# A change to a kernel

A Trainium2 kernel in raw Bass. Each change is traced through the code before it is run; then its result is given, and at the end why.

## The inputs

From the reference program:

~~~python
kernel_name = 'mk_gnn_preln_d1_gnn_r32_a49891'
_drawn_inputs = setup_inputs
def setup_inputs(seed: int=0):
    np.random.seed(seed)
    _w = jnp.asarray
    def _rec_inputs():
        import jax
        import jax.numpy as jnp
        _gk = jax.random.key(seed)
        x = -0.0006008 + 1.001 * jax.random.normal(jax.random.fold_in(_gk, 1), (3125, 256), jnp.float32)
        src = jax.random.randint(jax.random.fold_in(_gk, 2), (50000,), 0, 3125, jnp.int32)
        dst = jnp.minimum((3125 * jax.random.uniform(jax.random.fold_in(_gk, 3), (50000,)) ** 2.0).astype(jnp.int32), 99999)
        _o = jnp.argsort(dst, stable=True)
        src = src[_o]
        dst = dst[_o]
        return (x, src, dst)
    x, src, dst = _rec_inputs()
    def _L0_gnn_setup():
        import jax, jax.numpy as jnp
        import numpy as np
        N_NODES = 10000
        N_EDGES = 10000
        IN_CH = 256
        LATENT = 128
        OUT_CH = 256
        def _glorot(key, fan_in, fan_out):
            s = jnp.sqrt(2.0 / (fan_in + fan_out)).astype(jnp.float32)
            return jax.random.normal(key, (fan_in, fan_out), dtype=jnp.float32) * s
        def _sage_conv(x, src, dst, Wl, Wr, b):
            n = x.shape[0]
            agg = jax.ops.segment_sum(x[src], dst, num_segments=n)
            deg = jax.ops.segment_sum(jnp.ones_like(dst, dtype=x.dtype), dst, num_segments=n)
            mean = agg / jnp.maximum(deg, 1.0)[:, None]
            return mean @ Wl + x @ Wr + b
        key = jax.random.key(seed)
        ks = jax.random.split(key, 16)
        x = jax.random.normal(ks[0], (N_NODES, IN_CH), dtype=jnp.float32)
        edge_index = jax.random.randint(ks[1], (2, N_EDGES), 0, N_NODES, dtype=jnp.int64)
        dims = [(IN_CH, 2 * LATENT), (2 * LATENT, LATENT), (LATENT, 2 * LATENT), (2 * LATENT, OUT_CH)]
        params = {}
        for i, (fi, fo) in enumerate(dims, start=1):
            params[f'Wl{i}'] = _glorot(ks[2 + 3 * (i - 1)], fi, fo)
            params[f'Wr{i}'] = _glorot(ks[3 + 3 * (i - 1)], fi, fo)
            params[f'b{i}'] = jnp.zeros((fo,), dtype=jnp.float32)
        return {'x': x, 'edge_index': edge_index, **params}
    _L0_gnn_all = _L0_gnn_setup()
    _L0_gnn_in = {k: v for k, v in _L0_gnn_all.items() if k in ('Wl1', 'Wr1', 'b1', 'Wl2', 'Wr2', 'b2', 'Wl3', 'Wr3', 'b3', 'Wl4', 'Wr4', 'b4')}
    del _L0_gnn_all
    return {'x': x, 'src': src, 'dst': dst, 'L0_gnn_Wl1': _L0_gnn_in['Wl1'], 'L0_gnn_Wr1': _L0_gnn_in['Wr1'], 'L0_gnn_b1': _L0_gnn_in['b1'], 'L0_gnn_Wl2': _L0_gnn_in['Wl2'], 'L0_gnn_Wr2': _L0_gnn_in['Wr2'], 'L0_gnn_b2': _L0_gnn_in['b2'], 'L0_gnn_Wl3': _L0_gnn_in['Wl3'], 'L0_gnn_Wr3': _L0_gnn_in['Wr3'], 'L0_gnn_b3': _L0_gnn_in['b3'], 'L0_gnn_Wl4': _L0_gnn_in['Wl4'], 'L0_gnn_Wr4': _L0_gnn_in['Wr4'], 'L0_gnn_b4': _L0_gnn_in['b4']}
def setup_inputs(seed=0):
    import zlib
    import numpy as np
    out = dict(_drawn_inputs(seed))
    spreads = {'L0_gnn_b1': (0.0, 0.1),
     'L0_gnn_b2': (0.0, 0.1),
     'L0_gnn_b3': (0.0, 0.1),
     'L0_gnn_b4': (0.0, 0.1)}
    factors = {}
    for name, (base, spread) in spreads.items():
        noise = np.random.default_rng([zlib.crc32(name.encode()), seed]).standard_normal(out[name].shape)
        drawn = base * np.exp(spread * noise) if base else spread * noise
        out[name] = jnp.asarray(drawn.astype(out[name].dtype))
    for name, factor in factors.items():
        out[name] = (out[name] * factor).astype(out[name].dtype)
    return out
~~~

## The kernel

This version passes the check below. Parts that the changes do not touch are left out, as marked.

~~~python
import concourse.bass as bass
from concourse import mybir
from contextlib import ExitStack, contextmanager
class Order:
    def __init__(self, engine, semaphore):
        self.engine, self.semaphore, self.count, self.before = engine, semaphore, 0, 0
    def after(self, instruction):
        instruction.then_inc(self.semaphore, 1)
        self.count += 1
        self.engine.wait_ge(self.semaphore, self.before + self.count)
    @contextmanager
    def rounds(self, done_rounds, per_round, n_rounds):
        start = self.count
        self.before, self.count = done_rounds * per_round + start, 0
        yield
        assert self.count == per_round, (self.count, per_round)
        self.before, self.count = 0, start + per_round * n_rounds
def sage_stack_kernel(nc, x, src, dst, Wl1, Wr1, b1, Wl2, Wr2, b2, Wl3, Wr3, b3, Wl4, Wr4, b4, out):
    f32, f16, bf16, i32 = mybir.dt.float32, mybir.dt.float16, mybir.dt.bfloat16, mybir.dt.int32
    ALU, ACT, AX = mybir.AluOpType, mybir.ActivationFunctionType, mybir.AxisListType
    P = 128
    N, D = x.shape
    E = src.shape[0]
    F2 = Wl2.shape[1]
    NT = -(-N // P)
    TAIL = N - (NT - 1) * P
    TPC = 4
    CH = TPC * P
    NFULL = (NT - 1) // TPC
    NCH = NFULL + 1
    assert NFULL * TPC == NT - 1 and 0 < TAIL <= P
    ET = -(-E // P)
    EG = -(-ET // P)
    WIN = 8
    PAIRS = -(-N // (2 * WIN))
    NWIN = 2 * PAIRS
    WPC = CH // WIN
    WTAIL = NWIN - NFULL * WPC
    KEYS = WIN * NT
    NPAD = NWIN * WIN
# ... lines 41 to 43 left out
    WP = NWIN // WCOLS
    assert WP * WCOLS == NWIN and WP <= P
    RING = 6
    BATCH = 4
    STEPS = ([20, 11, 9, 8, 7, 6, 6, 6] + [5] * 8 + [4] * 8 + [3] * 96 + [2] * NWIN)[:NWIN]
    def pairs_of(c):
        return list(range(c * WPC // 2, min((c + 1) * WPC // 2, PAIRS)))
    def steps_of(pairs):
        return sum(STEPS[2 * w] + STEPS[2 * w + 1] for w in pairs)
    ORDER = [NFULL - 1, NFULL] + list(range(NFULL - 2, -1, -1))
# ... lines 54 to 68 left out
    NSTEPS = -(-sum(STEPS) // RING) * RING
    assert KEYS <= 256 and P <= KEYS
    assert NSTEPS <= 1024
    RUNS = []
    for w in (2 * pair + half for pair in FILL for half in range(2)):
        at = HOT_AT[w // 2] + STEPS[w - 1] * (w % 2)
# ... lines 75 to 91 stand in the diff
        return steps_of(FILL[:filled_after(q)])
    TCOLS = (ET + max(STEPS) + BATCH + 1) // 2 * 2
    H0_SCALE = 2048.0
# ... lines 95 to 98 left out
    with ctx:
# ... lines 100 to 103 left out
        def sem(name):
            return ctx.enter_context(nc.semaphore(name))
        counts = sb("counts", [P, NT, NPAD], f16)
# ... lines 107 to 114 left out
        hot_key = part[1].rearrange("p (g n r) -> p g n r", g=2, r=RING)
        numbers_to = part[2].bitcast(bf16).rearrange("p (n r) -> p n r", r=RING)
        edge_src, step_src, step_key = (part[i].bitcast(bf16) for i in (3, 4, 6))
        edge_key = part[5].bitcast(f32)
# ... lines 119 to 122 left out
        plan = sb("plan", [1, NWIN, 2], i32)
        heavy = sb("heavy", [1, NCH], i32)
# ... lines 125 to 129 left out
        partsT = sb("partsT", [P, 2, CH], f16)
        newH = sb("newH", [P, TPC, 2, D], f16)
        rdeg = sb("rdeg", [P, CH], f32)
        ident16 = sb("ident16", [P, P], f16)
        columns = sb("columns", [P, 12], f32)
        bT = columns[:, 0:5]
# ... lines 136 to 145 stand in the diff
        def taker(room):
            def take(*shape):
                size = 1
# ... lines 149 to 159 left out
        XROWS = NCH
        x_in = [region(0, ORDER[2] * CH, [c])(TPC, D) for c in range(NCH)]
        lasting = region(CH, ORDER[2] * CH, range(XROWS, XROWS + 8))
# ... lines 163 to 184 left out
        lo = scratch(WCOLS)
        hi = scratch(WCOLS)
        tile_number = scratch(EG)
# ... lines 188 to 194 stand in the diff
        more_tiles = planning(NWIN)
        rounds_i = more_tiles.bitcast(i32)
        rounds_f = planning(NWIN)
        heavy_up = planning(NWIN)
        steps_row = planning(NWIN)
        place_up = planning(NWIN)
# ... lines 201 to 216 left out
        degree_ps = pb("degree_ps", [P, 512], f32)
        agg_ps = pb("agg_ps", [P, 2, 512], f32)
        lin_ps = pb("lin_ps", [P, 2, 512], f32)
        turn_ps = pb("turn_ps", [P, 2 * TPC, P], f16)
        rdeg_d = nc.dram_tensor("rdeg_d", [1, NCH * CH], f32, kind="Internal").ap()
# ... lines 222 to 238 left out
        plan_made = sem("plan_made")
        squares_made = sem("squares_made")
        squares_summed = sem("squares_summed")
        norms_made = sem("norms_made")
# ... lines 243 to 255 left out
        h0T_copied = sem("h0T_copied")
        hot_made = sem("hot_made")
        hot_used = sem("hot_used")
        window_counted = sem("window_counted")
# ... lines 260 to 271 stand in the diff
        hT_stored = [sem(f"hT{i}_stored") for i in range(4)]
        L = range(5)
# ... lines 274 to 276 left out
        agg_scaled = [sem(f"agg_scaled_{i}") for i in L]
# ... lines 278 to 280 left out
        low_done = [sem(f"low_done_{i}") for i in L]
# ... lines 282 to 285 left out
        summed = sem("summed")
# ... lines 287 to 306 left out
        def chunk_at(q):
            return ORDER[q] if isinstance(q, int) else q * -1 + NFULL
        def size_of(c):
            return LAST if isinstance(c, int) and c == NFULL else FULL
        def both(q, full, last):
            return full * q - (full - last if not isinstance(q, int) or q > 1 else 0)
        def over_places(eng, do):
            do(1, 1)
            do(2, 0)
            with eng.Fori(1, NCH // 2) as i:
                do(2 * i + 1, 1)
# ... lines 318 to 326 stand in the diff
            sp.wait_ge(pads_set, 2)
            full = E // P // P * P
            more = E // P - full
            for rows_, edges in ((src_rows, src), (dst_rows, dst)):
                sp.dma_start(rows_[:, 0:full // P, :],
# ... lines 332 to 338 left out
            def load_x(c):
                n, t = size_of(c)
                if n == CH:
                    sp.dma_start(x_in[c], x_chunk(c)).then_inc(x_loaded[c], 16)
                else:
                    sp.wait_ge(tail_cleared, 1)
                    sp.dma_start(x_in[c][0:n, 0, :], x[c * CH:N, :]).then_inc(x_loaded[c], 16)
            def x_chunk(c):
                return x[chunk_cols(c, CH), :].rearrange("(t p) f -> p t f", p=P)
            def store_h0T(c):
                n, t = size_of(c)
                sp.wait_ge(h0T_copied, 2 * (c + 1))
                sp.dma_start(hT_d[0][:, :, chunk_cols(c, n)], newT[:, :, 0:n]).then_inc(hT_stored[0], 16)
# ... lines 352 to 354 left out
            def small(dst_ap, src_ap, scattered=False):
                nonlocal nw
                nw += 1
                sp.dma_start(dst_ap, src_ap, allow_slow_non_contiguous=scattered).then_inc(weights_loaded, 16)
# ... lines 359 to 373 left out
            for l in (1, 2, 3, 4):
                sp.wait_ge(hT_stored[l - 1], 16 * NCH)
                def load_self(q):
                    c = chunk_at(q)
                    n, t = size_of(c)
                    sp.dma_start(selfT[:, 0:SELF[l], 0:n], hT_d[l - 1][:, 0:SELF[l], chunk_cols(c, n)]
                                 ).then_inc(self_loaded[l], 16)
                def load_rdeg(q):
                    c = chunk_at(q)
                    n, t = size_of(c)
# ... lines 384 to 393 stand in the diff
                    sp.wait_ge(relu_done[l], NEW[l] * (q + 1))
                    sp.dma_start(hT_d[l][:, 0:NEW[l], chunk_cols(c, n)], newT[:, 0:NEW[l], 0:n]
                                 ).then_inc(hT_stored[l], 16)
                def store_H(q):
                    c = chunk_at(q)
                    n, t = size_of(c)
                    sp.wait_ge(turn_copied[l], TURNS[l] * (q + 1))
                    sp.dma_start(H_d[l][:, bass.ds(c * TPC, t), :], newH_flat(2 * F2 * TURNS[l])[:, 0:t, :]
                                 ).then_inc(H_stored[l], 16)
                def store_out(q):
                    c = chunk_at(q)
                    n, t = size_of(c)
                    sp.wait_ge(out_made, both(q + 1, 2, 1))
# ... lines 407 to 410 left out
                    else:
                        sp.dma_start(out[c * CH:N, :], o[0:n, 0, :]).then_inc(out_stored, 16)
                def load_x4(q):
                    c = chunk_at(q)
                    n, t = size_of(c)
                    if n == CH:
                        sp.dma_start(x4[:, :, :], x_chunk(c)).then_inc(x4_loaded, 16)
                    else:
                        sp.dma_start(x4[0:n, 0, :], x[c * CH:N, :]).then_inc(x4_loaded, 16)
                def after(q, last=False):
                    sp.wait_ge(lin_done[l], both(q + 1, LIN[l], 1 if l == 4 else LIN[l]))
                    if not last:
                        load_self(q + 1)
                        if l > 1:
                            sp.wait_ge(agg_scaled[l], AGG[l] * (q + 1))
# ... lines 426 to 442 stand in the diff
                if l == 2:
                    sp.dma_start(Wr2_sb, Wr2.rearrange("(k p) n -> p k n", p=P)).then_inc(late_loaded, 16)
                    for i, w in enumerate((Wl3, Wr3)):
                        sp.dma_start(W3[:, i, :], w).then_inc(late_loaded, 16)
                    sp.dma_start(b4rows, b4.rearrange("(o n) -> o n", o=1).broadcast_to([P, D])
# ... lines 448 to 453 left out
                after(0)
                after(1)
# ... lines 456 to 461 stand in the diff
                    H_to = (H[:, :, :, :] if TURNS[l] == 2 else Hn).rearrange("p t h f -> p t (h f)")
                    for c in ORDER[:-1]:
                        a, b = c * TPC, c * TPC + size_of(c)[1]
                        sp.dma_start(H_to[:, a:b, :], H_d[l][:, a:b, :]).then_inc(H_loaded[c], 16)
                after(NCH - 1, last=True)
                if l < 4:
                    sp.wait_ge(H_stored[l], 16 * NCH)
                    a = ORDER[-1] * TPC
                    sp.dma_start(H_to[:, a:a + TPC, :], H_d[l][:, a:a + TPC, :]).then_inc(H_loaded[ORDER[-1]], 16)
            sp.wait_ge(out_stored, 16 * NCH)
        @block.gpsimd
        def _(pool):
# ... lines 474 to 480 left out
            made = 1
            assert made == CONSTS_TURN
            def numbers(ap, pattern, base=0, rows=0):
                nonlocal made
                made += 1
                nc.gpsimd.iota(ap, pattern=pattern, base=base, channel_multiplier=rows,
                               allow_small_or_imprecise_dtypes=True).then_inc(consts_made, 1)
# ... lines 488 to 498 left out
            for w, n, k, at in RUNS:
                cols = slice(at, at + n * k)
                numbers(step_number[:, cols], [[0, n], [1, k]])
                numbers(step_win_key[:, cols], [[-KEYS, n], [0, k]], base=-KEYS * w)
                numbers(steps_row[:, w:w + n], [[0, n]], base=k)
            idle = slice(sum(STEPS), NSTEPS)
# ... lines 505 to 511 stand in the diff
            fill(ones32, 1.0)
            fill(unscale[:, 0:1], 1.0 / H0_SCALE)
            pool.wait_ge(consts_made, made)
            made += 1
            nc.gpsimd.tensor_copy(ident16[:, :], ident32[:, :]).then_inc(consts_made, 1)
# ... lines 517 to 525 left out
            bias_x(0)
            bias_x(1)
            with pool.Fori(2, NCH) as q:
# ... lines 529 to 544 stand in the diff
            v = nc.vector
            v.memset(x_in[NFULL][:, 0, :], 0.0).then_inc(tail_cleared, 1)
            dve.wait_ge(edges_loaded, 16 * 6)
# ... lines 548 to 566 left out
            def h0_shift(c):
# ... lines 568 to 570 left out
                v.scalar_tensor_tensor(out=shift[:, c, 0:t], in0=moments[:, 0:t, 0], scalar=-1.0,
                                       in1=rstd[:, c, 0:t], op0=ALU.mult, op1=ALU.mult).then_inc(shift_made, 1)
            def h0_rest(c):
# ... lines 574 to 576 left out
                v.scalar_tensor_tensor(out=H[:, tiles, 1, :], in0=x_in[c][:, 0:t, :], scalar=H0_SCALE,
                                       in1=H[:, tiles, 0, :], op0=ALU.mult, op1=ALU.subtract).then_inc(h0_low, 1)
# ... lines 579 to 582 left out
                v.tensor_copy(newT[:, 0, 0:nn], lin_ps[:, 0, 0:nn]).then_inc(h0T_copied, 1)
# ... lines 584 to 660 left out
            def square_weights():
                dve.wait_ge(weights_loaded, 16 * NW)
                for i in range(2):
# ... lines 664 to 666 left out
                    v.tensor_tensor(wsq3[i], W3s[i], W3s[i], ALU.mult).then_inc(squares_made, 1)
            def bound_h1():
                dve.wait_ge(norms_made, 1)
# ... lines 670 to 673 left out
            def bound_h2():
                dve.wait_ge(rows_rooted, 1)
                dve.wait_ge(norms_made, 2)
# ... lines 677 to 684 left out
            def bound_h3():
                dve.wait_ge(rows_rooted, 2)
                dve.wait_ge(norms_made, 3)
                order.after(v.tensor_tensor(bound, norm3[0], norm3[1], ALU.add))
                order.after(v.tensor_scalar(bound, bound, rownorm[:, 3:4], None, ALU.mult))
                with_bias(D, 2)
                order.after(v.tensor_reduce(out=tops[:, 2:3], in_=bound, axis=AX.X, op=ALU.max))
                order.after(v.tensor_scalar(tops, tops, 1e-30, 1.0 / FP16_ROOM, ALU.max, ALU.mult))
                order.after(v.reciprocal(tops, tops))
# ... lines 694 to 702 stand in the diff
                    if at % RING == 0:
                        if group >= 2:
                            dve.wait_ge(hot_used, (group - 1) * RING)
                        v.tensor_tensor(hot_src[:, group % 2, :, :], numbers_to[:, 0:P, :],
                                        step_src[:, at:at + RING].unsqueeze(1).broadcast_to([P, P, RING]),
                                        ALU.is_equal)
                        v.tensor_tensor(hot_key[:, group % 2, :, :], numbers_to,
                                        step_key[:, at:at + RING].unsqueeze(1).broadcast_to([P, KEYS, RING]),
                                        ALU.is_equal).then_inc(hot_made, 1)
            def heavy_of(q):
                if not DUE.get(q):
                    return
# ... lines 715 to 730 stand in the diff
                    heavy_windows(dve, c, regs, rounds)
                dve.wait_ge(batch_used, dve.snap(batches, min_val=0, max_val=NWIN * ET) + 1)
            def scale_agg(l, q, bank):
# ... lines 734 to 739 stand in the diff
                    dve.wait_ge(agg_done[l], AGG[l] * q + h + 1)
                    v.scalar_tensor_tensor(out=aggT[:, h, 0:n], in0=(agg_ps, window_ps)[bank][:, h, 0:n],
                                           scalar=unscale[:, l - 1:l], in1=rdeg[:, 0:n], op0=ALU.mult,
                                           op1=ALU.mult).then_inc(agg_scaled[l], 1)
            def low_part(l, q, h):
                n, t = size_of(chunk_at(q))
                dve.wait_ge(high_done[l], TURNS[l] * q + h + 1)
                v.scalar_tensor_tensor(out=partsT[:, 1, 0:n], in0=(lin_ps if l == 1 else newT)[:, h, 0:n],
                                       scalar=scale[:, l - 1:l], in1=partsT[:, 0, 0:n], op0=ALU.mult,
                                       op1=ALU.subtract).then_inc(low_done[l], 1)
            def copy_turned(l, q, h):
# ... lines 751 to 754 left out
                rows_ = P if n == CH else n
                to = newH_flat(2 * F2 * TURNS[l])[0:rows_, 0:t, :].rearrange(
                    "p t (a f) -> p t a f", a=2)[:, :, :, h * P:(h + 1) * P]
                v.tensor_copy(to, turn_ps[0:rows_, 0:2 * t, :].rearrange("p (t a) f -> p t a f", a=2)
# ... lines 759 to 770 stand in the diff
                    plan_heavy()
                if i % slots == 0:
                    c = i // slots + 1
                    if c < NCH:
                        h0_rest(c)
                    if c + 1 < NCH:
                        h0_shift(c + 1)
# ... lines 778 to 783 stand in the diff
                    if kind == "window":
                        window(k)
                    if kind == "summed":
# ... lines 787 to 800 left out
            def add_out(q):
                n, t = size_of(chunk_at(q))
                dve.wait_ge(x4_biased, both(q + 1, TPC, 1))
                if not isinstance(q, int) or q > 0:
                    dve.wait_ge(out_stored, 16 * q)
                rows_ = P if n == CH else n
                o = newT[:, :, :].rearrange("p a b -> p (a b)").rearrange("p (t f) -> p t f", t=TPC)
                for g, (at, k) in enumerate(((0, 2), (2, 2)) if n == CH else ((0, 1),)):
                    dve.wait_ge(lin_done[4], both(q, 2, 1) + g + 1)
                    v.tensor_tensor(o[0:rows_, at:at + k, :],
                                    lin_ps[0:rows_, g, 0:k * D].rearrange("p (t f) -> p t f", t=k),
                                    x4[0:rows_, at:at + k, :], ALU.add).then_inc(out_made, 1)
            for l in (2, 3, 4):
                def place(q, bank):
                    n, t = size_of(chunk_at(q))
                    scale_agg(l, q, bank)
                    if l == 2:
# ... lines 818 to 820 left out
                        v.tensor_tensor(newT[:, 1, 0:n], lin_ps[:, 0, 0:n], aggT[:, 0, 0:n], ALU.add
                                        ).then_inc(summed, 1)
# ... lines 823 to 830 left out
        def _(act):
# ... lines 832 to 834 left out
            def h0_root(c):
                n, t = size_of(c)
                act.wait_ge(moments_made, TPC * c + t)
                a.activation(rstd[:, c, 0:t], moments[:, 0:t, 1], ACT.Sqrt, bias=eps[:, 0:1]).then_inc(root_made, 1)
            def h0_relu(c):
# ... lines 840 to 844 left out
                act.wait_ge(h0_made, TPC * c + t)
                a.activation(H[:, c * TPC:c * TPC + t, 0, :], x_in[c][:, 0:t, :], ACT.Copy, scale=H0_SCALE
                             ).then_inc(h0_high, 1)
            def h0_copy(c):
# ... lines 849 to 852 left out
                a.activation(newT[:, 1, 0:t * P], lin_ps[:, 1, 0:t * P], ACT.Copy).then_inc(h0T_copied, 1)
            def norms(i):
# ... lines 855 to 858 left out
                ins.then_inc(norms_made, 1)
# ... lines 860 to 863 left out
            def store_window(w):
                act.wait_ge(window_counted, FILL_AT[w] + 1)
# ... lines 866 to 872 stand in the diff
                def store(w, first, n):
                    act.wait_ge(heavy_counted, act.snap(done_heavy, min_val=0, max_val=NWIN) + 1)
                    a.activation(counts[:, :, bass.ds(w * WIN, WIN)],
                                 window_ps[:, 0, 0:KEYS].rearrange("p (w t) -> p t w", w=WIN),
                                 ACT.Copy).then_inc(heavy_stored, 1)
# ... lines 878 to 883 stand in the diff
                if not isinstance(q, int) or q > 0:
                    act.wait_ge(hT_stored[l], 16 * q)
                    act.wait_ge(low_done[l], TURNS[l] * q)
                for h in range(NEW[l]):
                    if l == 2:
                        act.wait_ge(summed, q + 1)
# ... lines 890 to 913 left out
            for i, (_, w) in enumerate(e for e in script(-1) if e[0] == "window"):
                if i % slots == 0:
# ... lines 916 to 918 left out
                    if c + 1 < NCH:
                        h0_relu(c + 1)
# ... lines 921 to 926 stand in the diff
                    if kind == "window":
                        store_window(k)
                    if kind != "sum":
# ... lines 930 to 935 stand in the diff
                        relu(1, q - 1)
                    if q >= 1 and k == HIGH_K:
# ... lines 938 to 951 left out
        def _(pe):
# ... lines 953 to 955 left out
            for a in range(2):
                for g in range(EG):
                    last = m(lin_ps[:, a, g * P:(g + 1) * P], span[:, a, g:g + 1].broadcast_to([P, P]), ident32[:, :],
                             start=True, stop=True)
            last.then_inc(spans_turned, 1)
            for a, rows_ in enumerate((within_f, key_f)):
                pe.wait_ge(edge_rows_ready, a + 1)
                for g in range(EG):
                    last = nc.tensor.transpose(window_ps[:, 1 - a, g * P:(g + 1) * P], rows_[:, g, :], ident32[:, :])
                last.then_inc(edges_turned, 1)
            def turn_range(column):
                for h in range(WCOLS):
                    last = m(degree_ps[:, h * WP:(h + 1) * WP], column[0:WP, h:h + 1].broadcast_to([WP, P]),
                             ident32[0:WP, 0:WP], start=True, stop=True)
                last.then_inc(ranges_turned, 1)
            pe.wait_ge(ranges_found, 1)
            turn_range(lo)
            def h0_turn(c):
# ... lines 974 to 977 left out
                for f in range(2):
                    for i in range(t):
                        last = nc.tensor.transpose(lin_ps[:, f, i * P:(i + 1) * P],
# ... lines 981 to 984 left out
            for a, rows_ in enumerate((within_f, key_f)):
                for at in range(0, NSTEPS, 512):
                    n = min(512, NSTEPS - at)
                    for g in range(EG):
                        last = m((agg_ps, window_ps)[a][:, at // 512, 0:n], rows_[:, g, :], chosen[g][:, at:at + n],
                                 start=(g == 0), stop=(g == EG - 1))
                last.then_inc(steps_turned, 1)
# ... lines 992 to 996 left out
            def squares(i):
                sq, width, halves = ((wsq1, D, 2), (wsq2, F2, 2), (wsq3, D, 1))[i]
                pe.wait_ge(squares_made, 2)
                if i == 0:
                    pe.wait_ge(h0T_copied, 2 * NCH)
                if i == 2:
                    pe.wait_ge(norms_made, 1)
                for j in range(2):
                    for k in range(halves):
                        last = m(lin_ps[:, i % 2, j * width:(j + 1) * width], ones32,
                                 sq[j][:, k, :] if halves == 2 else sq[j], start=(k == 0), stop=(k == halves - 1))
                last.then_inc(squares_summed, 1)
# ... lines 1009 to 1013 left out
            def window(w):
# ... lines 1015 to 1018 left out
                for i in range(steps_of([w])):
                    k = HOT_AT[w] + i
                    cols = slice(0, KEYS) if i < STEPS[2 * w] else slice(KEYS, 2 * KEYS)
                    if k % RING == 0:
                        pe.wait_ge(hot_made, k // RING + 1)
# ... lines 1024 to 1030 stand in the diff
            pe.reg_mov(done_heavy, 0)
            pe.sem_inc(batch_used, 1)
            pe.sem_inc(heavy_stored, 1)
            def heavy_of(q):
# ... lines 1035 to 1037 left out
                def add(w, first, n):
                    pe.wait_ge(heavy_stored, pe.snap(done_heavy, min_val=0, max_val=NWIN) + 1)
# ... lines 1040 to 1042 left out
                    with pe.Fori(0, n):
                        pe.wait_ge(batch_made, pe.snap(batches, min_val=0, max_val=NWIN * ET) + 1)
                        for j in range(BATCH):
                            last = m(window_ps[:, 0, 0:KEYS], hot_src[:, heavy_group(q), :, j], hot_key[:, heavy_group(q), :, j], start=False,
                                     stop=False)
                        last.then_inc(batch_used, 1)
# ... lines 1049 to 1053 left out
                pe.wait_ge(heavy_stored, pe.snap(done_heavy, min_val=0, max_val=NWIN) + 1)
            def lin(l, q):
                n, t = size_of(chunk_at(q))
                pe.wait_ge(agg_scaled[l], AGG[l] * (q + 1))
                pe.wait_ge(self_loaded[l], 16 * (q + 1))
                if l == 4:
                    if not isinstance(q, int) or q > 0:
                        pe.wait_ge(out_made, both(q, 2, 1))
                    for g in range(2 if n == CH else 1):
                        for i in range(2 if n == CH else 1):
                            rows_ = P if n == CH else n
# ... lines 1065 to 1067 left out
                            for j, (h, w) in enumerate(ops):
                                last = m(lin_ps[0:rows_, g, i * D:(i + 1) * D], h, w, start=(j == 0),
# ... lines 1070 to 1074 left out
                for h in range(1 if l == 2 else 2):
# ... lines 1076 to 1083 left out
                    for i, (w, r) in enumerate(ops):
                        last = m(lin_ps[:, h, 0:n], w, r, start=(i == 0), stop=(i == len(ops) - 1))
                    last.then_inc(lin_done[l], 1)
            def narrow(q):
                n, t = size_of(chunk_at(q))
                pe.wait_ge(relu_done[1], 2 * (q + 1))
                for k in range(2):
                    last = m(lin_ps[:, 0, 0:n], Wl2_sb[:, k, :], newT[:, k, 0:n], start=(k == 0), stop=(k == 1))
                last.then_inc(narrow_done, 1)
            def turn(l, q, h):
                n, t = size_of(chunk_at(q))
                pe.wait_ge(low_done[l], TURNS[l] * q + h + 1)
                if not (isinstance(q, int) and q == 0 and h == 0):
                    pe.wait_ge(turn_copied[l], TURNS[l] * q + h)
                rows_ = P if n == CH else n
                for i in range(t):
                    for part in range(2):
                        last = nc.tensor.transpose(turn_ps[0:rows_, 2 * i + part, :],
                                                   partsT[:, part, i * P:i * P + rows_], ident16[:, :])
                last.then_inc(turned[l], 1)
            def add_sources(l, q, bank, k, first, final):
# ... lines 1105 to 1107 left out
                for h in range(AGG[l]):
                    for part in range(2):
                        last = m((agg_ps, window_ps)[bank][:, h, 0:n], H_of[:, k, part, h * P:(h + 1) * P],
                                 counts[:, k, chunk_cols(c, n)], start=first and part == 0,
# ... lines 1112 to 1147 stand in the diff
                        narrow(q - 1)
                    if q >= 1 and k == TURN_K:
                        turn(1, q - 1, 0)
# ... lines 1151 to 1154 left out
            for l in (2, 3, 4):
# ... lines 1156 to 1161 left out
                def place(q, bank):
                    between = rest(q - 1)
                    if not isinstance(q, int) or q > 1:
                        pe.wait_ge(agg_scaled[l], AGG[l] * (q - 1))
# ... lines 1166 to 1169 left out
                pe.wait_ge(agg_scaled[l - 1], AGG[l - 1] * NCH)
# ... lines 1171 to 1181 left out
def kernel(**inputs):
# ... lines 1183 to 1188 left out
    for name in _INS:
        a = _np.ascontiguousarray(inputs[name])
        arrays[f"in_{name}_dram"] = a
        args.append(nc.dram_tensor(f"in_{name}_dram", a.shape, _mybir.dt.from_np(a.dtype), kind="ExternalInput").ap())
    args.append(nc.dram_tensor("out_0_dram", inputs['x'].shape, _mybir.dt.float32, kind="ExternalOutput").ap())
# ... lines 1194 to 1196 left out
~~~

## The check

Each version is built for the chip and then run in the instruction-level simulator with its race detector on. The run must end, and the outputs must be finite and agree with the reference within bounds. A version can fail by a data race, a semaphore race, a deadlock, NaN or inf, wrong values, a read of memory that it has not written, or a refusal by the build. The simulator fills memory that was never written with NaN and refuses most reads of bytes that still belong to an earlier tile.

## Change 1, to the kernel above

~~~diff
--- before.py
+++ after.py
@@ -75,17 +75,15 @@
         if not RUNS or RUNS[-1][2] != STEPS[w] or RUNS[-1][0] + RUNS[-1][1] != w:
             RUNS.append([w, 0, STEPS[w], at])
         RUNS[-1][1] += 1
-    TRAILING = 0.1
+    AHEAD = 2
     def script(q):
         events, left, total = [], list(FILLS[q]), steps_of(FILLS[q])
         for k in range(NT):
             if q >= 0:
                 events.append(("sum", k))
-            while left and total - steps_of(left) < total * (1 - TRAILING) * (k + 1) / NT:
+            while left and total - steps_of(left) < total * (k + 1) / (NT - AHEAD):
                 events.append(("window", left.pop(0)))
-            if k == NT - 1:
-                events.append(("summed", k))
-        return events + [("window", w) for w in left]
+        return events + [("summed", NT - 1)]
     def filled_after(q):
         return sum(len(FILLS[p]) for p in range(-1, q + 1))
     def hots_after(q):
@@ -136,10 +134,13 @@
         scale = columns[:, 5:8]
         unscale = columns[:, 8:12]
         upper = newH[:, TPC // 2:TPC, :, :].rearrange("p t h f -> p (t h f)")
-        win_key = upper[:, 0:2 * NWIN].bitcast(f32)
-        ones16 = upper[:, 2 * NWIN:2 * NWIN + P]
-        norm_parts = upper[:, 2 * NWIN + P:2 * NWIN + P + 4 * NCH * TPC].bitcast(f32).rearrange(
-            "p (a c t) -> p a c t", a=2, c=NCH)
+        win_number = upper[:, 0:NWIN]
+        ones16 = upper[:, NWIN:NWIN + P]
+        uppers = upper[:, NWIN + P:NWIN + P + 2 * (3 * NCH * TPC + P + 1)].bitcast(f32)
+        norm_parts = uppers[:, 0:2 * NCH * TPC].rearrange("p (a c t) -> p a c t", a=2, c=NCH)
+        rdeg_columns = uppers[:, 2 * NCH * TPC:3 * NCH * TPC].rearrange("p (q t) -> p q t", t=TPC)
+        ident32 = uppers[:, 3 * NCH * TPC:3 * NCH * TPC + P]
+        heavy_key = uppers[:, 3 * NCH * TPC + P:]
         rstd, shift = norm_parts[:, 0, :, :], norm_parts[:, 1, :, :]
         def region(first, last, rows_):
             return taker([[k, first // 2, last // 2] for k in rows_])
@@ -188,7 +189,6 @@
         W3s = [lasting(D) for _ in range(2)]
         Wr2s = lasting(2, F2)
         ones32 = lasting(P)
-        ident32 = lasting(P)
         bias_rows = [lasting(D) for _ in range(3)]
         planning = region(CH + 2 * D, ORDER[2] * CH, range(XROWS + 2, XROWS + 8))
         lo_row = planning(NWIN)
@@ -260,12 +260,15 @@
         window_stored = sem("window_stored")
         batch_made = sem("batch_made")
         batch_used = sem("batch_used")
+        heavy_key_made = sem("heavy_key_made")
         heavy_counted = sem("heavy_counted")
         heavy_stored = sem("heavy_stored")
         steps_chosen = sem("steps_chosen")
         steps_turned = sem("steps_turned")
         step_tables = sem("step_tables")
         degree_done = sem("degree_done")
+        degree_inverted = sem("degree_inverted")
+        degree_turned = sem("degree_turned")
         late_loaded = sem("late_loaded")
         rdeg_made = sem("rdeg_made")
         rdeg_stored = sem("rdeg_stored")
@@ -318,9 +321,10 @@
                 do(2 * i + 2, 0)
         def chunk_cols(c, n):
             return bass.ds(c * CH, n)
+        DEGREE_TURN_K, DEGREE_COPY_K = 5, 6
         LIN_K, NARROW_K, TURN_K = 1, 8, 14
         RELU_K, HIGH_K = 3, 10
-        LOW_K, DEGREE_K, COPY_K = 11, 14, 16
+        LOW_K, DEGREE_K, COPY_K = 11, 0, 16
         block = ctx.enter_context(nc.Block())
         @block.sync
         def _(sp):
@@ -384,10 +388,12 @@
                     sp.dma_start(rdeg[:, 0:n], rdeg_d[0:1, chunk_cols(c, n)].broadcast_to([P, n])
                                  ).then_inc(rdeg_loaded[l], 16)
                 def store_rdeg(q):
-                    c = chunk_at(q)
+                    c = ORDER[q]
                     n, t = size_of(c)
-                    sp.wait_ge(rdeg_made, q + 1)
-                    sp.dma_start(rdeg_d[0:1, chunk_cols(c, n)], rdeg[0:1, 0:n]).then_inc(rdeg_stored, 16)
+                    rows_ = P if n == CH else n
+                    sp.dma_start(rdeg_d[0, c * CH:c * CH + n].rearrange("(t p) -> p t", p=rows_),
+                                 rdeg_columns[0:rows_, q, 0:t], allow_slow_non_contiguous=True
+                                 ).then_inc(rdeg_stored, 16)
                 def store_new(q):
                     c = chunk_at(q)
                     n, t = size_of(c)
@@ -426,17 +432,13 @@
                             load_rdeg(q + 1)
                     if l < 4:
                         store_new(q)
-                        if l == 1 and not last:
-                            store_rdeg(q + 1)
                         store_H(q)
                     else:
                         store_out(q)
                         if not last:
                             load_x4(q + 1)
                 load_self(0)
-                if l == 1:
-                    store_rdeg(0)
-                else:
+                if l > 1:
                     if l == 2:
                         sp.wait_ge(rdeg_stored, 16 * NCH)
                     load_rdeg(0)
@@ -456,6 +458,10 @@
                 with sp.Fori(2, NCH - 2) as q:
                     after(q)
                 after(NCH - 2)
+                if l == 1:
+                    sp.wait_ge(degree_inverted, NCH)
+                    for q in range(NCH):
+                        store_rdeg(q)
                 if l < 4:
                     sp.wait_ge(agg_done[l], AGG[l] * NCH)
                     sp.wait_ge(H_stored[l], 16 * (NCH - 1))
@@ -505,7 +511,7 @@
             fill(step_tile[:, idle], 0.0)
             fill(step_win_key[:, idle], -float(KEYS * NWIN))
             numbers(numbers_to, [[1, KEYS], [0, RING]])
-            numbers(win_key, [[-KEYS, NWIN]])
+            numbers(win_number, [[1, NWIN]])
             numbers(place_up[:, 0:NFULL * WPC], [[0, NFULL], [1, WPC]], base=1)
             numbers(place_up[:, NFULL * WPC:], [[1, WTAIL]], base=1)
             fill(ones16[:, :], 1.0)
@@ -529,16 +535,20 @@
                 bias_x(q)
         def heavy_group(q):
             return (hots_after(q) // RING + 1) % 2
+        def heavy_registers(eng, name):
+            return ([eng.alloc_register(f"{name}_plan{i}") for i in range(2)],
+                    [eng.alloc_register(f"{name}_heavy{c}") for c in range(NCH)])
+        def load_heavy(eng, regs):
+            eng.wait_ge(plan_made, 3)
+            eng.load(regs[1], heavy[0:1, :])
         def heavy_windows(eng, c, regs, do):
-            eng.wait_ge(plan_made, 3)
-            eng.load(regs[0:1], heavy[0:1, c:c + 1])
-            n_heavy = eng.snap(regs[0], min_val=0, max_val=WPC)
+            n_heavy = eng.snap(regs[1][c], min_val=0, max_val=WPC)
             with eng.If(n_heavy > 0):
                 with eng.Fori(0, n_heavy) as i:
                     w = (c * WPC + i).with_bounds(min_val=0, max_val=NWIN - 1)
-                    eng.load(regs[1:3], plan[0:1, bass.ds(w, 1), :])
-                    do(w, eng.snap(regs[1], min_val=0, max_val=ET + max(STEPS)),
-                       eng.snap(regs[2], min_val=1, max_val=ET))
+                    eng.load(regs[0], plan[0:1, bass.ds(w, 1), :])
+                    do(w, eng.snap(regs[0][0], min_val=0, max_val=ET + max(STEPS)),
+                       eng.snap(regs[0][1], min_val=1, max_val=ET))
         @block.vector
         def _(dve):
             order = Order(dve, dve_order)
@@ -694,9 +704,11 @@
                 order.after(v.tensor_single_scalar(scale[:, :].bitcast(i32), tops.bitcast(i32), 0x7F800000,
                                                    ALU.bitwise_and))
                 v.reciprocal(unscale[:, 1:4], scale[:, :]).then_inc(scales_made, 1)
-            regs = [dve.alloc_register(f"dve_plan{i}") for i in range(3)]
+            regs = heavy_registers(dve, "dve")
             batches = dve.alloc_register("dve_batches")
+            keys_made = dve.alloc_register("dve_keys")
             dve.reg_mov(batches, 0)
+            dve.reg_mov(keys_made, 0)
             def window(w):
                 for at in range(HOT_AT[w], HOT_AT[w] + steps_of([w])):
                     group = at // RING
@@ -715,16 +727,23 @@
                 done = hots_after(q)
                 dve.wait_ge(hot_used, done)
                 def rounds(w, first, n):
+                    dve.wait_ge(batch_used, dve.snap(batches, min_val=0, max_val=NWIN * ET) + 1)
+                    v.tensor_single_scalar(heavy_key, win_number[:, bass.ds(w, 1)], -float(KEYS), ALU.mult
+                                           ).then_inc(heavy_key_made, 1)
+                    dve.reg_add(keys_made, keys_made, 1)
                     with dve.Fori(0, n) as r:
-                        made = dve.snap(batches, min_val=0, max_val=NWIN * ET)
-                        dve.wait_ge(batch_used, made + 1)
+                        made = dve.snap(batches, min_val=0, max_val=NWIN * ET) + 1
+                        keys = dve.snap(keys_made, min_val=1, max_val=NWIN)
                         tile = (first + BATCH * r).with_bounds(min_val=0, max_val=TCOLS - BATCH)
+                        dve.wait_ge(heavy_key_made, keys)
+                        dve.wait_ge(batch_used, made)
                         v.tensor_tensor(hot_src[:, heavy_group(q), :, 0:BATCH], numbers_to[:, 0:P, 0:BATCH],
                                         edge_src[:, bass.ds(tile, BATCH)].unsqueeze(1).broadcast_to(
                                             [P, P, BATCH]), ALU.is_equal)
                         for j in range(BATCH):
-                            last = v.tensor_scalar(hot_key[:, heavy_group(q), :, j], numbers_to[:, :, 0], edge_key[:, bass.ds(tile + j, 1)],
-                                                   win_key[:, bass.ds(w, 1)], ALU.subtract, ALU.is_equal)
+                            last = v.tensor_scalar(hot_key[:, heavy_group(q), :, j], numbers_to[:, :, 0],
+                                                   edge_key[:, bass.ds(tile + j, 1)], heavy_key, ALU.subtract,
+                                                   ALU.is_equal)
                         last.then_inc(batch_made, 1)
                         dve.reg_add(batches, batches, 1)
                 for c in DUE[q]:
@@ -734,6 +753,8 @@
                 n, t = size_of(chunk_at(q))
                 if l > 1:
                     dve.wait_ge(rdeg_loaded[l], 16 * (q + 1))
+                else:
+                    dve.wait_ge(rdeg_made, q + 1)
                 if not isinstance(q, int) or q > 0:
                     dve.wait_ge(lin_done[l], both(q, LIN[l], 1 if l == 4 else LIN[l]))
                 for h in range(AGG[l]):
@@ -759,12 +780,11 @@
                               ).then_inc(turn_copied[l], 1)
             def degrees(q):
                 n, t = size_of(chunk_at(q))
+                rows_ = P if n == CH else n
                 dve.wait_ge(degree_done, q + 1)
-                if q > 0:
-                    dve.wait_ge(rdeg_stored, 16 * q)
-                order.after(v.tensor_scalar(rdeg[:, 0:n], degree_ps[:, 0:n], 1.0, None, ALU.max))
-                order.after(v.reciprocal(rdeg[:, 0:n], rdeg[:, 0:n]))
-                dve.sem_inc(rdeg_made, 1)
+                order.after(v.tensor_scalar(rdeg_columns[0:rows_, q, 0:t], lin_ps[0:rows_, 0, 0:2 * t].rearrange(
+                    "p (t a) -> p t a", a=2)[:, :, 0], 1.0, None, ALU.max))
+                v.reciprocal(rdeg_columns[0:rows_, q, 0:t], rdeg_columns[0:rows_, q, 0:t]).then_inc(degree_inverted, 1)
             slots = len(FILLS[-1]) // (NCH - 1)
             for i, (_, w) in enumerate(e for e in script(-1) if e[0] == "window"):
                 if i == slots // 2:
@@ -778,6 +798,7 @@
                     if c + 2 < NCH:
                         h0_moments(c + 2)
                 window(w)
+            load_heavy(dve, regs)
             heavy_of(-1)
             for q in range(NCH):
                 for kind, k in script(q):
@@ -866,7 +887,7 @@
                 a.activation(counts[:, :, 2 * w * WIN:2 * (w + 1) * WIN].rearrange("p t (a w) -> p a t w", a=2),
                              window_ps[:, FILL_AT[w] % 2, 0:2 * KEYS].rearrange("p (a w t) -> p a t w", a=2, w=WIN),
                              ACT.Copy).then_inc(window_stored, 1)
-            regs = [act.alloc_register(f"act_plan{i}") for i in range(3)]
+            regs = heavy_registers(act, "act")
             done_heavy = act.alloc_register("act_heavy")
             act.reg_mov(done_heavy, 0)
             def heavy_of(q):
@@ -878,6 +899,12 @@
                     act.reg_add(done_heavy, done_heavy, 1)
                 for c in DUE.get(q, []):
                     heavy_windows(act, c, regs, store)
+            def copy_degrees(q):
+                n, t = size_of(chunk_at(q))
+                act.wait_ge(degree_turned, q + 1)
+                if q > 0:
+                    act.wait_ge(agg_scaled[1], 2 * q)
+                a.activation(rdeg[:, 0:n], degree_ps[:, 0:n], ACT.Copy).then_inc(rdeg_made, 1)
             def relu(l, q):
                 n, t = size_of(chunk_at(q))
                 bias = {1: 0, 2: 2, 3: 3}[l]
@@ -921,6 +948,7 @@
                     if c + 2 < NCH:
                         h0_root(c + 2)
                 store_window(w)
+            load_heavy(act, regs)
             heavy_of(-1)
             for q in range(NCH):
                 for kind, k in script(q):
@@ -930,6 +958,8 @@
                         continue
                     if q == 0 and k in (4, 5, 9):
                         norms((4, 5, 9).index(k))
+                    if k == DEGREE_COPY_K:
+                        copy_degrees(q)
                     if q == 0 and k in (8, 12):
                         root_row((8, 12).index(k))
                     if q >= 1 and k == RELU_K:
@@ -1024,7 +1054,7 @@
                     m(window_ps[:, at % 2, cols], hot_src[:, k // RING % 2, :, k % RING], hot_key[:, k // RING % 2, :, k % RING],
                       start=False, stop=False).then_inc(hot_used, 1)
                 close_window(at % 2, window_counted)
-            regs = [pe.alloc_register(f"pe_plan{i}") for i in range(3)]
+            regs = heavy_registers(pe, "pe")
             batches = pe.alloc_register("pe_batches")
             done_heavy = pe.alloc_register("pe_heavy")
             pe.reg_mov(batches, 0)
@@ -1112,36 +1142,57 @@
                                  stop=final and part == 1)
                     if final:
                         last.then_inc(agg_done[l], 1)
-            def add_degrees(q, k):
+            def add_degrees(q):
                 c = chunk_at(q)
                 n, t = size_of(c)
-                last = m(degree_ps[:, 0:n], ones16[:, :], counts[:, k, chunk_cols(c, n)], start=(k == 0),
-                         stop=(k == NT - 1))
-                if k == NT - 1:
-                    last.then_inc(degree_done, 1)
+                rows_ = P if n == CH else n
+                if q == 0:
+                    pe.wait_ge(h0T_copied, 2 * NCH)
+                elif q == 1:
+                    pe.wait_ge(norms_made, 3)
+                else:
+                    pe.wait_ge(low_done[1], q - 1)
+                for i in range(t):
+                    for k in range(NT):
+                        last = m(lin_ps[0:rows_, 0, 2 * i:2 * i + 2], counts[:, k, bass.ds((c * TPC + i) * P, rows_)],
+                                 ones16[:, 0:2], start=(k == 0), stop=(k == NT - 1))
+                last.then_inc(degree_done, 1)
+            def turn_degrees(q):
+                n, t = size_of(chunk_at(q))
+                rows_ = P if n == CH else n
+                pe.wait_ge(degree_inverted, q + 1)
+                if q >= 1:
+                    pe.wait_ge(rdeg_made, q)
+                for i in range(t):
+                    last = m(degree_ps[:, i * P:i * P + rows_], rdeg_columns[0:rows_, q, i:i + 1].broadcast_to([rows_, P]),
+                             ident32[0:rows_, 0:rows_], start=True, stop=True)
+                last.then_inc(degree_turned, 1)
             pe.wait_ge(step_tables, 2 * -(-NSTEPS // 512))
             slots = len(FILLS[-1]) // (NCH - 1)
             for i, (_, w) in enumerate(e for e in script(-1) if e[0] == "window"):
                 if i % slots == 0 and i // slots + 1 < NCH:
                     h0_turn(i // slots + 1)
                 window(w)
+            load_heavy(pe, regs)
             heavy_of(-1)
             pe.wait_ge(h0_low, NCH)
             for q in range(NCH):
                 pe.wait_ge(window_stored, filled_after(q - 1))
+                add_degrees(q)
                 if q >= 1:
-                    pe.wait_ge(rdeg_made, q)
                     pe.wait_ge(agg_scaled[1], 2 * q)
                 for kind, k in script(q):
                     if kind == "window":
                         window(k)
                     if kind != "sum":
                         continue
-                    for d in range(2 * k, min(2 * k + 2, NT)):
-                        add_degrees(q, d)
+                    if k == 1:
+                        pe.wait_ge(degree_inverted, q + 1)
                     add_sources(1, q, 0, k, k == 0, k == NT - 1)
                     if q == 0 and k in (2, 3, 7):
                         squares((2, 3, 7).index(k))
+                    if k == DEGREE_TURN_K:
+                        turn_degrees(q)
                     if q >= 1 and k == LIN_K:
                         lin(1, q - 1)
                     if q >= 1 and k == NARROW_K:
~~~

### Trace

1. The hunks in order:
 - `script`: `TRAILING` becomes `AHEAD = 2`, and `summed` goes last.
 - The upper half of `newH` is re-cut into `win_number`, `ones16`, `norm_parts`, `rdeg_columns`, `ident32` and `heavy_key`.
 - `ident32` leaves `lasting`.
 - New semaphores: `heavy_key_made`, `degree_inverted`, `degree_turned`.
 - `DEGREE_K` goes from 14 to 0; `DEGREE_TURN_K` = 5 and `DEGREE_COPY_K` = 6 are new.
 - SP: `store_rdeg` reads `rdeg_columns` and is issued after `after(NCH - 2)`.
 - Pool: iota into `win_number`.
 - Heavy windows: counts are loaded once into registers, and `heavy_key` is made per window.
 - DVE: `scale_agg` waits on `rdeg_made` in layer 1, and `degrees` is rewritten.
 - ACT: `copy_degrees`.
 - PE: `add_degrees` goes to `lin_ps` bank 0 and `turn_degrees` to `degree_ps`, with moved waits.

2. Constants. N = 3125 gives NT = 25, TAIL = 53, NFULL = 6, NCH = 7, NWIN = 392, KEYS = 200 and ORDER = [5,6,4,3,2,1,0].

3. Does the re-cut fit? `upper` is 2·2·256 = 1024 f16. The old cut was 784+128+112 = 1024. The new one is 392+128+2·(84+128+1) = 946. The f32 view starts at byte 1040, a multiple of 4. Inside it lie 0:56 norms, 56:84 degrees (7×4), 84:212 identity and 212:213 the key. Nothing overlaps.

4. Does layer 1 overwrite `upper`? `copy_turned` writes `newH_flat(2 * F2 * TURNS[l])`. Layer 1 turns only h = 0, so it writes 4 tiles × 256 f16 = 1024, the lower half. A later layer with two turns does cover `upper`. By then the SP has passed `sp.wait_ge(rdeg_stored, 16 * NCH)`, and `rdeg_loaded` carries that to the DVE. PE reads of the identity and ones reach the DVE through `degree_turned`, `rdeg_made` and `degree_done`.

5. Removing `ident32` (128 f32) may shift `bias_rows` inside `lasting`, whose rows hold 768 f32. With `ones32` starting at 0, 256 or 512, each 256-wide bias row lands in the same row as before or earlier. The taker body is left out; no collision follows from the printed lines.

6. `script`: at k = 22 the limit is total·23/23 = total. `total - steps_of(left) < total` stays true while any window is left, so all are popped. For q = -1 only window events are used. Pop order is unchanged, so `HOT_AT` and `FILL_AT` still match. `FILLS` is left out, so which scratch columns are overwritten in phase 0 cannot be read; the regions end at chunk `ORDER[2]` = 4.

7. Is `lin_ps` bank 0 free for `add_degrees`?
 - q = 0: the wait is h0T_copied ≥ 14, the same count that `squares(0)` uses. The visible prologue calls `h0_rest` and `h0_turn` for every chunk before q = 0.
 - q = 1: norms_made ≥ 3 covers `squares(2)`, whose bank is 2 % 2 = 0. `lin(1, 0)` comes later, at k = 1.
 - q = 2: low_done[1] ≥ 1 means `low_part(1, 0)`, which itself waited on `high_done`, has read the narrow result. The same holds at q = 6 with 5.
 
 The bank is free in each case.

8. The arithmetic: out[0:rows, 2i:2i+2] = countsᵀ · ones, summed over 25 k. Each i starts a group after the previous one ended. The Trainium skill says a first matmul clears the bank's written bits, not its data, so finished groups keep their values. For the tail, t = 1, rows = 53 and the columns are 3072 to 3125. Counts are ready by the `window_stored` wait just above and the heavy wait before it.

9. DVE `degrees(q)` at k = 0 waits degree_done ≥ q+1, takes column 0 of each pair, maxes with 1, and waits through `order.after` before the in-place reciprocal. Could the PE write that bank meanwhile? Until k = 1 the PE writes only `agg_ps` and `window_ps`. At k = 1 `pe.wait_ge(degree_inverted, q + 1)` precedes `add_sources` and `lin`, and `squares(0)` is at k = 2. That collision is closed.

10. `turn_degrees`: K = rows, the stationary operand is a broadcast column and the moving one is the identity, so every partition receives column value n. This is the form of `turn_range`. `degree_ps` is reused after rdeg_made ≥ q. ACT copies after degree_turned ≥ q+1 and, for q > 0, agg_scaled[1] ≥ 2q, so the DVE has finished the previous `rdeg`. The DVE then waits rdeg_made ≥ q+1.

11. Is there a cycle? In phase q the DVE's `degrees(q)` at k = 0 waits only for PE's `add_degrees`. PE at k = 1 needs that DVE step; PE at k = 5 needs ACT of phase q-1; ACT at k = 6 needs PE's k = 5; the DVE's `summed` needs ACT's k = 6 and `lin` at PE k = 1. Each edge points backward in the event list. For q = 1, norms_made 3 comes from ACT at k = 9 of phase 0. For q = 6, low_done 5 comes from phase 5. None of these loops.

12. SP: degree_inverted ≥ 7 is met at DVE q = 6, k = 0. `after(5)` before it needs only phase 6 work. Destination views are [128,4] and [53,1], matching the sources, and the DMA carries the scattered flag. For layer 2's write to `rdeg`, the `hT_stored` wait at the top of l = 2 follows every `lin(1, …)`, hence every `agg_scaled`.

13. Heavy path. `win_number` reaches 391, exact in f16, and times -200 goes to f32, giving the old `win_key`. Both pointer scalars are f32, as the Trainium skill requires them to share a dtype. Could `heavy_key` be overwritten while read? `batch_used` ≥ batches+1 first means PE consumed every earlier batch, so the DVE reads that made them have ended. The read after the write waits `heavy_key_made` ≥ keys: the first window waits 1, the second 2. An empty `If` leaves the counter and register together.

14. `load_heavy` waits plan_made ≥ 3 on each of the three engines before any heavy work, and later `plan` loads follow it in program order. `heavy_registers` allocates seven count registers plus two per engine, beside the others such as `batches` and `done_heavy`. The Trainium skill does not state a limit; no refusal follows from the lines.

15. Forecast: no fault is established. The riskiest access is the DVE read of degrees from `lin_ps` bank 0, which PE reuses at k = 1; `pe.wait_ge(degree_inverted, q + 1)` closes it. What stays open is unseen: `FILLS` timing and the register load. A pass is expected.

Verdict before the run: it passes the check (chance of passing: 80 in 100).

### Result

The version passed the check.

## Why change 1 passed

A near version deadlocked:

~~~text
DeadlockException: Deadlock detected!
simulate(): machine quiescent with 46 timeline(s) still parked — deadlock:
  core 0 I-1257: parked on SemWait { wait: SyncWait { sync_type: semaphore, id: 150, ant_name: Some("degree_done"), wait_mode: sem_ge_imm, wait_value: Some(2), wait_reg: None }, receive_overhead_ns: 7 }
  core 0 I-2726: parked on SemWait { wait: SyncWait { sync_type: semaphore, id: 181, ant_name: Some("lin_done_1"), wait_mode: sem_ge_imm, wait_value: Some(1), wait_reg: None }, receive_overhead_ns: 8 }
[cut]
~~~

From that version to this one:

~~~diff
--- before.py
+++ after.py
@@ -732,9 +732,10 @@
                                            ).then_inc(heavy_key_made, 1)
                     dve.reg_add(keys_made, keys_made, 1)
-                    dve.wait_ge(heavy_key_made, dve.snap(keys_made, min_val=1, max_val=NWIN))
                     with dve.Fori(0, n) as r:
-                        made = dve.snap(batches, min_val=0, max_val=NWIN * ET)
-                        dve.wait_ge(batch_used, made + 1)
+                        made = dve.snap(batches, min_val=0, max_val=NWIN * ET) + 1
+                        keys = dve.snap(keys_made, min_val=1, max_val=NWIN)
                         tile = (first + BATCH * r).with_bounds(min_val=0, max_val=TCOLS - BATCH)
+                        dve.wait_ge(heavy_key_made, keys)
+                        dve.wait_ge(batch_used, made)
                         v.tensor_tensor(hot_src[:, heavy_group(q), :, 0:BATCH], numbers_to[:, 0:P, 0:BATCH],
                                         edge_src[:, bass.ds(tile, BATCH)].unsqueeze(1).broadcast_to(
@@ -1148,6 +1149,8 @@
                 if q == 0:
                     pe.wait_ge(h0T_copied, 2 * NCH)
+                elif q == 1:
+                    pe.wait_ge(norms_made, 3)
                 else:
-                    pe.wait_ge(low_done[1], q)
+                    pe.wait_ge(low_done[1], q - 1)
                 for i in range(t):
                     for k in range(NT):
~~~

The place most likely to break is the first wait of `add_degrees(q)`, which opens phase q on the tensor engine. It must prove `lin_ps` bank 0 free without asking for anything made later in that phase.

`low_part(1, q - 1)` runs in phase q at `LOW_K` = 11, after the vector engine's `degrees(q)` at `DEGREE_K` = 0. So only q-1 low parts exist when phase q opens. The passing lines ask for that: `pe.wait_ge(low_done[1], q - 1)` from q = 2, and for q = 1 `pe.wait_ge(norms_made, 3)`, met in phase 0 at k = 9 after `squares(2)` used bank 0.

The near version asked for `low_done[1]` ≥ q. At q = 1 the tensor engine waits for 1, `degrees(1)` waits for degree_done 2, and the first `low_part` stands behind `degrees(1)`. The message names that wait: I-1257 parked on "degree_done" with wait_value 2. I-2726, parked on lin_done_1 ≥ 1, follows, since `lin(1, 0)` stands behind `add_degrees(1)`. The tensor engine's own parked wait is in the cut part, so its place in the cycle is read from the code. The other hunk, which moves the `heavy_key_made` wait into the loop, is not this fault: the vector engine is parked on degree_done, not on heavy_key_made.

The rule is from the code: a wait at the head of an in-order stream may need only increments that do not depend on what follows it.

The trace in hindsight. Step 11 decided it: it placed norms_made 3 in phase 0 and low_done 5 in phase 5, both before the `add_degrees` that waits. Step 7 shows that the same counts also free bank 0, since `low_part(1, 0)` reads the narrow result itself. One sentence of step 7 overstates: the printed loops call `h0_rest` and `h0_turn` for chunks 1 to 6, and the calls for chunk 0 are not printed. 

Steps 5 and 6 rested on left-out lines, the taker body and `FILLS`; step 4 used `newH_flat` and steps 9 and 11 the dispatch on `DEGREE_K`, and step 11 and the cause above that on `LOW_K`, also not printed. The printed `narrow(q - 1)` in phase q, whose result `low_part(1, q - 1)` reads, agrees with it. The pass settles these doubts, and step 14's register load, for the build and simulator only; a chip was not run.

To carry over. When work moves to the head of a software-pipelined phase and borrows a PSUM bank, count how many increments of its guard semaphore exist before that phase starts, and check the first phase apart, where another user of the bank may be the last reader.
